# A change to a kernel

A Trainium2 kernel in raw Bass. Each change is traced through the code before it is run; then its result is given, and at the end why.

## The inputs

From the reference program:

~~~python
kernel_name = 'mk_xattn_ffn_d1_seqx_r4_9c85bd'
~~~

The reference program's inputs, by name, type and shape:

~~~text
x: float32 [8, 512, 256]
ctx_1024: float32 [8, 512, 256]
L0_xattn_Wq: float32 [256, 256]
L0_xattn_Wkv: float32 [256, 512]
L0_xattn_Wo: float32 [256, 256]
L0_xattn_rel_bias: float32 [32, 16]
L0_ffn_gate_weight: float32 [32, 256]
L0_ffn_e_score_correction_bias: float32 [32]
L0_ffn_experts_gate_up: float32 [32, 256, 256]
L0_ffn_experts_down: float32 [32, 256, 128]
L0_ffn_shared_gate_w: float32 [256, 256]
L0_ffn_shared_up_w: float32 [256, 256]
L0_ffn_shared_down_w: float32 [256, 256]
~~~

## The kernel

This version passes the check below. Parts that the changes do not touch are left out, as marked.

~~~python
import numpy as np
import concourse.bass as bass
import concourse.mybir as mybir
from contextlib import ExitStack
F32 = mybir.dt.float32
BF16 = mybir.dt.bfloat16
I32 = mybir.dt.int32
U32 = mybir.dt.uint32
ALU = mybir.AluOpType
ACT = mybir.ActivationFunctionType
X = mybir.AxisListType.X
P = 128
B, S, E = 8, 512, 256
H, D = 16, 16
TB = S // P
# ... lines 16 to 25 left out
KQ = len(TERMS) * D
# ... lines 27 to 29 left out
VW = 32
CH = 2 * TB * 4
NS = H * TB
NE, TOPK, NG, TOPG, SCALE = 32, 6, 8, 4, 2.5
GS = NE // NG
FI, SI = 128, 256
REG = B * S + P
# ... lines 37 to 39 left out
NY = TOPK * B * S
SENT = -1e30
class Count:
    def __init__(self, sem, per=1, ahead=2):
        self.sem, self.per, self.ahead = sem, per, ahead
    def value(self, n, part=None):
        return (n + self.ahead) * self.per + (self.per if part is None else part)
def stand_alone(eng, passed):
    eng.sem_inc(passed, 1)
def build(nc, a, out):
    ctx = ExitStack()
    counts = []
    def sem(name):
        return ctx.enter_context(nc.semaphore(name))
    def count(name, per=1, ahead=2):
        c = Count(sem(name), per, ahead)
        counts.append(c)
        return c
    def dram(name, shape, dt):
        return nc.dram_tensor(name, shape, dt, kind="Internal").ap()
# ... lines 60 to 66 stand in the diff
            negmax=dram("negmax", [B, 3, NS, P], BF16),
            x1=dram("x1", [B, P, TB, E], F32),
            base=dram("base", [B, P, TB, E], F32),
            slots=dram("slots", [PADS + P, ROWW], F32),
            tiletab=dram("tiletab", [2, P, 2], I32),
            y=dram("y", [NY, E], F32),
        )
        passed = sem("passed")
        c1, c2 = project_counts(count, sem), attend_counts(count, sem)
        c3, c4, c5 = route_counts(count, sem), expert_counts(count, sem), combine_counts(count, sem)
        with ExitStack() as held:
            ident = held.enter_context(nc.sbuf_tensor("ident", [P, P], F32))
            identb = held.enter_context(nc.sbuf_tensor("identb", [P, P], BF16))
            with (
                nc.sbuf_tensor("near", [P, H, NEAR_W], F32) as near,
                nc.sbuf_tensor("qs", [P, 2, H, S], BF16) as qs,
                nc.sbuf_tensor("ks", [P, 2, H, S], BF16) as ks,
            ):
                tables_out, tables_in = sem("tables_out"), sem("tables_in")
                with (
                    nc.sbuf_tensor("ediag", [H, DIAG], F32) as ediag,
                    nc.sbuf_tensor("krows16", [KS - ROW_MAX, S], BF16) as krows16,
                    nc.sbuf_tensor("fparts", [H, 3, TB * S], BF16) as fparts,
                ):
                    prepare(nc, a, sc, counts, sem, ident, identb, ediag, krows16, fparts, tables_out)
                    project(nc, a, sc, c1, passed, ident, near, tables_out, tables_in, qs, ks, c2)
                attend(nc, a, sc, c2, passed, ident, identb, near, qs, ks)
            with nc.sbuf_tensor("tiles", [1, 2, 2 * P], I32) as tiles:
                with nc.sbuf_tensor("weights", [P, NE * WE], F32) as weights:
                    route(nc, a, sc, c3, passed, ident, tiles, weights, c4["weights"])
                    experts(nc, a, sc, c4, passed, ident, tiles, weights)
            combine(nc, a, sc, c5, out)
def prepare(nc, a, sc, counts, sem, ident, identb, ediag, krows16, fparts, tables_out):
    loaded, dve, pe, act = (sem("prep_" + n) for n in ("loaded", "dve", "pe", "act"))
    with (
        nc.sbuf_tensor("rel", [H, BUCKETS], F32) as rel,
        nc.sbuf_tensor("relmax", [H, 1], F32) as relmax,
        nc.sbuf_tensor("relT", [BUCKETS, H], F32) as relT,
        nc.sbuf_tensor("oh_diag", [BUCKETS, DIAG], F32) as oh_diag,
        nc.sbuf_tensor("oh_far", [BUCKETS, TB * S], F32) as oh_far,
        nc.sbuf_tensor("krows32", [KS - ROW_MAX, S], F32) as krows32,
        nc.sbuf_tensor("frest", [H, 2, TB * S], F32) as frest,
        nc.psum_tensor("pt", [BUCKETS, H], F32) as pt,
        nc.psum_tensor("pd", [H, 512], F32) as pd,
        nc.psum_tensor("pf", [H, TB * S], F32) as pf,
        nc.Block() as block,
    ):
        @block.sync
        def _(sp):
# ... lines 116 to 124 left out
            skewed = bass.AP(tensor=sc["diag"].tensor, offset=0, ap=[[P * (DIAG + P), H], [DIAG + P + 1, P], [1, DIAG]])
            sp.dma_start(skewed, ediag[:, :].rearrange("h (o i) -> h o i", o=1).to_broadcast([H, P, DIAG])).then_inc(tables_out, 16)
# ... lines 127 to 150 left out
            v.tensor_copy(krows16[:, :], krows32[:, :]).then_inc(dve, 1)
        @block.scalar
        def _(s):
            s.wait_ge(pe, 2)
            s.activation(ediag[:, :], pd[:, 0:DIAG], ACT.Exp).then_inc(act, 1)
        @block.tensor
        def _(t):
            t.wait_ge(dve, 3)
            t.transpose(pt[:, :], frest[:, 0, 0:BUCKETS], ident[0:H, 0:H]).then_inc(pe, 1)
            t.wait_ge(dve, 4)
            t.matmul(pd[:, 0:DIAG], relT[:, :], oh_diag[:, :], start=True, stop=True)
            for k in range(TB):
                last = t.matmul(pf[:, k * S:(k + 1) * S], relT[:, :], oh_far[:, k * S:(k + 1) * S], start=True, stop=True)
# ... lines 164 to 170 stand in the diff
        tp=count("pr_tp", 2), xnT=count("pr_xnT", 2), mm=count("pr_mm", 4), part1=count("pr_part1", 4),
        rest=count("pr_rest", 4), part2=count("pr_part2", 4), part3=count("pr_part3", 4),
        vmm=count("pr_vmm", 2), v=count("pr_v", 2),
    )
def project(nc, a, sc, c, passed, ident, near, tables_out, tables_in, qs, ks, c2):
    def pair(name, shape, dt=F32):
        return [es.enter_context(nc.sbuf_tensor(f"pr_{name}{u}", shape, dt)) for u in range(2)]
    with ExitStack() as es:
        wq = es.enter_context(nc.sbuf_tensor("wq", [P, EC, E], F32))
        wkv = es.enter_context(nc.sbuf_tensor("wkv", [P, EC, 2 * E], F32))
# ... lines 181 to 187 stand in the diff
        block = es.enter_context(nc.Block())
        x_rows = a["x"].rearrange("(b t p) e -> b p t e", b=B, t=TB)
        cT_cols = a["ctxT"].rearrange("(c p) (b s) -> b p c s", p=P, b=B)
        parts_d = sc["parts"].rearrange("b k (m p) t s -> b p (k m) (t s)", p=P)
        @block.sync
        def _(sp):
            def load_x(n, u):
                sp.dma_start(x[u][:, :, :], x_rows[bass.ds(n, 1)].rearrange("o p t e -> (o p) t e")).then_inc(c["x_in"][u].sem, 16)
            def load_c(n, u):
                sp.dma_start(cT[u][:, :, :], cT_cols[bass.ds(n, 1)].rearrange("o p c s -> (o p) c s")).then_inc(c["c_in"][u].sem, 16)
            def step(n, u, last):
                if not last:
                    sp.wait_ge(c["xn"].sem, c["xn"].value(n))
                    load_x(n + 2, u)
                sp.wait_ge(c["part3"].sem, c["part3"].value(n))
# ... lines 203 to 210 stand in the diff
            sp.dma_start(wq[:, :, :], a["wq"].rearrange("(c p) e -> p c e", p=P)).then_inc(c["weights"], 16)
            sp.dma_start(wkv[:, :, :], a["wkv"].rearrange("(c p) e -> p c e", p=P)).then_inc(c["weights"], 16)
            load_c(0, 0)
            load_x(1, 1)
            load_c(1, 1)
            sp.wait_ge(tables_out, 80)
            sp.dma_start(near[:, :, :], sc["diag"][:, :, P - 1:P - 1 + NEAR_W].rearrange("h k j -> k h j")).then_inc(tables_in, 16)
            with sp.Fori(0, B // 2 - 1) as it:
                for u in range(2):
# ... lines 220 to 227 stand in the diff
                sp.dma_start(qs[ROW_FAR:KS, u, :, :], sc["far"].rearrange("p k h s -> (p k) h s")).then_inc(c2["rows"], 16)
            sp.wait_ge(tables_in, 16)
            for u in range(2):
                sp.wait_ge(c["parts_out"][u].sem, c["parts_out"][u].value(B // 2 - 1))
# ... lines 232 to 243 stand in the diff
                g.tensor_scalar(var[u][:, :], mv[u][:, :, 1], EPS, None, ALU.add).then_inc(c["rstd"].sem, 1)
                g.wait_ge(c["rstd"].sem, c["rstd"].value(n, 1))
                g.tensor_tensor(rstd[u][:, :], var[u][:, :], half[:, :], ALU.pow).then_inc(c["rstd"].sem, 1)
            with g.Fori(0, B // 2) as it:
                for u in range(2):
                    body(it * 2 + u, u)
        @block.vector
        def _(v):
            def stats(n, u, it):
                v.wait_ge(c["x_in"][u].sem, c["x_in"][u].value(it))
                v.wait_ge(c["rstd"].sem, c["rstd"].value(n - 2))
                v.wait_ge(c["xn"].sem, c["xn"].value(n - 2))
                for t in range(TB):
                    v.bn_stats(st[u][:, t, :], x[u][:, t, :]).then_inc(c["stats"].sem, 1)
                v.wait_ge(c["stats"].sem, c["stats"].value(n, TB))
                stand_alone(v, passed)
                for t in range(TB):
                    v.bn_aggr(mv[u][:, t, :], st[u][:, t, :]).then_inc(c["stats"].sem, 1)
            def normalise(n, u):
                v.wait_ge(c["rstd"].sem, c["rstd"].value(n))
                v.wait_ge(c["tp"].sem, c["tp"].value(n - 2))
                for t in range(TB):
                    v.tensor_scalar(xn[u][:, t, :], x[u][:, t, :], mv[u][:, t, 0:1], rstd[u][:, t:t + 1],
                                    ALU.subtract, ALU.mult).then_inc(c["xn"].sem, 1)
            def split(n, u, it, last):
                v.wait_ge(c["parts_out"][u].sem, c["parts_out"][u].value(it - 1))
                for w in range(4 + 1):
                    if w < 4:
                        v.wait_ge(c["part1"].sem, c["part1"].value(n, w + 1))
                        v.wait_ge(c["part3"].sem, c["part3"].value(n, w - 1))
                        v.tensor_sub(rest[w % 2][:, :], qk[w][:, :], parts[u][:, w, 0, :]).then_inc(c["rest"].sem, 1)
                    if w >= 1:
                        v.wait_ge(c["part2"].sem, c["part2"].value(n, w))
# ... lines 277 to 283 stand in the diff
                if not last:
                    stats(n + 1, 1 - u, it + u)
                split(n, u, it, last)
            with v.Fori(0, B // 2 - 1) as it:
                for u in range(2):
                    body(it * 2 + u, u, it, False)
            body(B - 2, 0, B // 2 - 1, False)
            body(B - 1, 1, B // 2 - 1, True)
        @block.scalar
        def _(s):
            def xnT_out(n, u):
                for i in range(EC):
                    s.wait_ge(c["tp"].sem, c["tp"].value(n, i + 1))
                    s.wait_ge(c["mm"].sem, c["mm"].value(n - 2, 2))
                    s.copy(xnT[u][:, i, :], tp[i][:, :]).then_inc(c["xnT"].sem, 1)
            def body(n, u, it, last):
                s.wait_ge(c["parts_out"][u].sem, c["parts_out"][u].value(it - 1))
                for w in range(4 + 1):
                    if w < 4:
                        s.wait_ge(c["mm"].sem, c["mm"].value(n, w + 1))
                        s.copy(parts[u][:, w, 0, :], qk[w][:, :]).then_inc(c["part1"].sem, 1)
                    if w >= 1:
                        s.wait_ge(c["rest"].sem, c["rest"].value(n, w))
                        s.copy(parts[u][:, w - 1, 1, :], rest[(w - 1) % 2][:, :]).then_inc(c["part2"].sem, 1)
# ... lines 308 to 318 stand in the diff
                    body(it * 2 + u, u, it, False)
            body(B - 2, 0, B // 2 - 1, False)
            body(B - 1, 1, B // 2 - 1, True)
        @block.tensor
        def _(t_):
            def transposes(n, u):
                for i in range(EC):
                    t_.wait_ge(c["xn"].sem, c["xn"].value(n))
                    t_.wait_ge(c["xnT"].sem, c["xnT"].value(n - 1, i + 1))
                    for t in range(TB):
                        last = t_.transpose(tp[i][:, t * P:(t + 1) * P], xn[u][:, t, i * P:(i + 1) * P], ident[:, :])
                    last.then_inc(c["tp"].sem, 1)
            def body(n, u, it, last):
                for w in range(4):
# ... lines 333 to 337 left out
                    t_.wait_ge(c["rest"].sem, c["rest"].value(n - 1, w + 1))
# ... lines 339 to 343 left out
                for k2 in range(2):
                    t_.wait_ge(c["v"].sem, c["v"].value(n - 1, k2 + 1))
                    for k in range(2):
                        kb = 2 * k2 + k
                        for i in range(EC):
                            mm = t_.matmul(vp[k2][:, k, :], cT[u][:, i, kb * P:(kb + 1) * P], wkv[:, i, E:2 * E],
                                           start=(i == 0), stop=(i == EC - 1))
                    mm.then_inc(c["vmm"].sem, 1)
                if not last:
                    transposes(n + 1, 1 - u)
            t_.wait_ge(c["weights"], 32)
            transposes(0, 0)
            with t_.Fori(0, B // 2 - 1) as it:
                for u in range(2):
                    body(it * 2 + u, u, it, False)
            body(B - 2, 0, B // 2 - 1, False)
            body(B - 1, 1, B // 2 - 1, True)
def attend_counts(count, sem):
    return dict(
# ... lines 363 to 369 stand in the diff
        onp=count("at_onp", EC), onT=count("at_onT", EC), wo=count("at_wo", 2), x1=count("at_x1", 2),
    )
NH2 = NS // 2
def score_tiles(k, first):
    if not first:
        return [(1, 2 * k), (1, 2 * k + 1)]
    if k < CH // 4:
        return [(0, NH2 + 4 * k + i) for i in range(4)]
    if k < CH // 2:
        return [(1, 4 * (k - CH // 4) + i) for i in range(4)]
    return [(1, 2 * k), (1, 2 * k + 1)]
AT_MAX, AT_MAX_BACK = CH // 2 - 1, CH // 2 + 1
def second_half_at(first):
    return (CH // 4, CH // 4 + 1, CH // 4 + 2) if first else (0, 2, 3)
AT_O_LAST, AT_ON0, AT_ON1, AT_WO0, AT_WO1 = 4, 6, 8, 10, 11
AT_O = [12, 20, 28]
def load_stacks(sp, sc, qs, ks, loaded, n, odd, half):
    heads = slice(H // 2 * half, H // 2 * (half + 1))
    for i, (qi, ki) in enumerate(TERMS):
        for k, dst, part in ((0, qs, qi), (1, ks, ki)):
            src = sc["parts"][bass.ds(n, 1), k, heads.start * D:heads.stop * D, part, :].rearrange("o (h d) s -> (o d) h s", d=D)
            sp.dma_start(dst[i * D:(i + 1) * D, odd, heads, :], src).then_inc(loaded[half].sem, 16)
def near_range(kb):
    lo, hi = kb * P + NEAR_LO, kb * P + NEAR_LO + NEAR_W
    return max(lo, 0), min(hi, S), max(lo, 0) - lo
def attend(nc, a, sc, c, passed, ident, identb, near, qs, ks):
    with ExitStack() as es:
        def sb(name, shape, dt=F32):
            return es.enter_context(nc.sbuf_tensor("at_" + name, shape, dt))
# ... lines 399 to 405 stand in the diff
        on = sb("on", [P, TB, E])
        onT = sb("onT", [P, EC, S])
        res, x1 = sb("res", [P, TB, E]), sb("x1", [P, TB, E])
        nm, nmr, nmb, nmT = sb("nm", [P, NS]), sb("nmr", [P, 2, NS]), sb("nmb", [P, 3, NS], BF16), sb("nmT", [NH2, 2, 3, P], BF16)
        sp_ = [ps(f"s{i}", [P, S]) for i in range(3)]
        st_ = [ps(f"st{i}", [P, S]) for i in range(3)]
        op = ps("o", [P, S])
        mp = ps("m", [P, TB, P])
        mpb = mp[:, :, :].rearrange("p a b -> p (a b)").bitcast(BF16)
        block = es.enter_context(nc.Block())
        x_rows = a["x"].rearrange("(b t p) e -> b p t e", b=B, t=TB)
        @block.sync
        def _(sp):
            def stacks(n, odd, half):
                load_stacks(sp, sc, qs, ks, c["stack"], n, odd, half)
            def maxima(n, odd, i):
                sp.wait_ge(c["nmT"].sem, c["nmT"].value(n, i + 1))
                sp.dma_start(sc["negmax"][bass.ds(n, 1), :, NH2 * i:NH2 * (i + 1)].rearrange("o t c q -> (o c) t q"),
                             nmT[:, i, :, :]).then_inc(c["nm_out"][i].sem, 16)
# ... lines 425 to 433 stand in the diff
            def residual(n):
# ... lines 435 to 440 stand in the diff
                    stacks(n + 1, 1 - odd, 1)
                if not first:
# ... lines 443 to 459 stand in the diff
            with sp.Fori(0, B // 2 - 2) as it:
                for u in range(2):
                    batch(it * 2 + (1 + u), 1 - u, False, False)
            batch(B - 3, 1, False, False)
            batch(B - 2, 0, False, False, True)
            batch(B - 1, 1, False, True)
            store(B - 1)
            sp.wait_ge(c["x1_out"].sem, c["x1_out"].value(B - 1))
        @block.vector
        def _(v):
            def row_max(n, j):
                v.wait_ge(c["s"].sem, c["s"].value(n, j + 1))
                if j == 0:
# ... lines 473 to 487 left out
            def normalise(n, g):
                v.wait_ge(c["op"].sem, c["op"].value(n, g + 1))
                heads = mp[:, :, :].rearrange("p t (h w) -> p t h w", w=VW)
                v.wait_ge(c["on"].sem, c["on"].value(n, g))
                v.reciprocal(rc[:, :, :], heads[:, :, :, D]).then_inc(c["rc"].sem, 1)
                v.wait_ge(c["rc"].sem, c["rc"].value(n, g + 1))
                v.wait_ge(c["onp"].sem, c["onp"].value(n - 1))
                v.tensor_tensor(on[:, :, 4 * g * D:4 * (g + 1) * D].rearrange("p t (h d) -> p t h d", d=D), heads[:, :, :, 0:D],
                                rc[:, :, :].rearrange("p t (h o) -> p t h o", o=1).to_broadcast([P, TB, 4, D]), ALU.mult).then_inc(c["on"].sem, 1)
# ... lines 497 to 503 left out
            def batch(n, first, last):
                for k in range(CH):
# ... lines 506 to 514 left out
                    if not first and k in (AT_WO0, AT_WO1):
                        add_residual(n - 1, (AT_WO0, AT_WO1).index(k))
                    if k - 1 in AT_O:
                        normalise(n, AT_O.index(k - 1))
# ... lines 519 to 524 left out
            batch(B - 1, False, True)
            normalise(B - 1, 3)
            for i in range(2):
                add_residual(B - 1, i)
        @block.scalar
        def _(s):
            def exp(n, k):
                s.wait_ge(c["pv"].sem, c["pv"].value(n, (k - 4) // 2 + 1))
                for j in range(2):
                    m = 2 * k + j
                    s.wait_ge(c["st"].sem, c["st"].value(n, m + 1))
                    s.activation(pr[k % 4][:, j, :], st_[m % 3][:, :], ACT.Exp).then_inc(c["ex"].sem, 1)
            def o_out(n, g):
# ... lines 538 to 543 stand in the diff
                s.copy(onT[:, i, :], mp[:, :, :].rearrange("p a b -> p (a b)")).then_inc(c["onT"].sem, 1)
            def nmT_out(n, i):
                s.wait_ge(c["nmp"].sem, c["nmp"].value(n, i + 1))
                s.wait_ge(c["nm_out"][i].sem, c["nm_out"][i].value(n - 1))
                s.copy(nmT[:, i, :, :].rearrange("c t q -> c (t q)"), mpb[0:NH2, 0:3 * P]).then_inc(c["nmT"].sem, 1)
            def batch(n, first, last):
# ... lines 550 to 564 stand in the diff
                batch(n, False, False)
            batch(B - 1, False, True)
            o_out(B - 1, 3)
            for i in range(EC):
                onT_out(B - 1, i)
        @block.gpsimd
        def _(g_):
            def batch(n):
                for k in range(CH):
                    g, kb, two = k // 8, k // 2 % TB, k % 2
                    lo, hi, at = near_range(kb)
                    h = 4 * g + 2 * two
# ... lines 577 to 582 stand in the diff
        def _(t):
            def scores(n, odd, j):
                h, qb = j // TB, j % TB
                if j == 0 or j >= 3:
                    t.wait_ge(c["mx"].sem, c["mx"].value(n, max(j - 2, 0)))
                if j in (0, NH2):
                    stack = c["stack"][j // NH2]
                    t.wait_ge(stack.sem, stack.value(n))
                t.matmul(sp_[j % 3][:, :], qs[0:KQ, odd, h, qb * P:(qb + 1) * P], ks[0:KQ, odd, h, :], start=True, stop=True).then_inc(c["s"].sem, 1)
            def chunk(n, odd, k, between):
                g, kb, two = k // 8, k // 2 % TB, k % 2
                if k in (0, CH // 2):
                    nm_in = c["nm_in"][k // (CH // 2)]
                    t.wait_ge(nm_in.sem, nm_in.value(n))
                for j in range(2):
                    h = 4 * g + 2 * two + j
                    if j:
                        between()
                    m = 2 * k + j
                    if m == 0 or m >= 3:
                        t.wait_ge(c["ex"].sem, c["ex"].value(n, max(m - 2, 0)))
                    t.matmul(st_[m % 3][:, :], ks[0:KS, odd, h, kb * P:(kb + 1) * P], qs[0:KS, odd, h, :],
                             start=True, stop=True).then_inc(c["st"].sem, 1)
            def values(n, i):
# ... lines 607 to 613 stand in the diff
                    last = t.matmul(op[32 * hh:32 * hh + VW, :], vt[:, kb, 4 * g + hh, :], pr[k % 4][:, hh % 2, :],
                                    start=(kb == 0), stop=(kb == TB - 1))
                last.then_inc(c["pv"].sem, 1)
            def o_back(n, g, misc_free):
                t.wait_ge(c["o"].sem, c["o"].value(n, g + 1))
                misc_free()
                for q in range(TB):
                    last = t.transpose(mp[:, q, :], o_sb[g % 2][:, q * P:(q + 1) * P], ident[:, :])
                last.then_inc(c["op"].sem, 1)
            def on_back(n, i):
                if i == 0:
                    t.wait_ge(c["on"].sem, c["on"].value(n))
                else:
# ... lines 627 to 648 left out
            def batch(n, odd, first, last):
                for k in range(CH):
                    todo = [] if last else score_tiles(k, first)
                    def one():
                        if todo:
                            ahead, j = todo.pop(0)
                            scores(n + ahead, (odd + ahead) % 2, j)
                    chunk(n, odd, k, one)
                    one()
                    if k == 1 and not first:
                        values(n - 1, CH // 2 - 1)
# ... lines 660 to 666 left out
                    if not first:
# ... lines 668 to 670 left out
                        if k in (AT_ON0, AT_ON1):
                            on_back(n - 1, (AT_ON0, AT_ON1).index(k))
                        if k in (AT_WO0, AT_WO1):
                            project_out(n - 1, (AT_WO0, AT_WO1).index(k))
                    if k == AT_MAX_BACK and not last:
                        maxima_back(n + 1, 0, lambda: t.wait_ge(c["on"].sem, c["on"].value(n, 1)))
                    if k in AT_O:
                        g = AT_O.index(k)
# ... lines 679 to 698 left out
            values(B - 1, CH // 2 - 1)
# ... lines 700 to 704 left out
def route_counts(count, sem):
    return dict(
        once=sem("rt_once"), init=sem("rt_init"), end=sem("rt_end"), pads=sem("rt_pads"), padrow=sem("rt_padrow"),
        tab=sem("rt_tab"), tiles=sem("rt_tiles"), dummy=sem("rt_dummy"),
        x_in=[count(f"rt_x_in{u}", 16) for u in range(2)], base_in=[count(f"rt_base_in{u}", 16) for u in range(2)], base_out=[count(f"rt_base_out{u}", 16) for u in range(2)],
        scat=[count(f"rt_scat{u}", 16 * TB * TOPK, 0) for u in range(2)],
        stats=count("rt_stats", 8), rstd=count("rt_rstd", 2), xn=count("rt_xn", TB), tp=count("rt_tp", 2),
        xT=count("rt_xT", 2), lg=count("rt_lg"), ex=count("rt_ex"), r=count("rt_r", R_STEPS),
        cnt=count("rt_cnt"), up=count("rt_up", TB), silu=count("rt_silu", TB), h=count("rt_h", TB),
        ht=count("rt_ht", TB), hT=count("rt_hT", TB), dn=count("rt_dn", TB), base=count("rt_base", TB), rows=count("rt_rows", TB),
    )
R_STEPS = 46
def route(nc, a, sc, c, passed, ident, tiles, weights, weights_in):
    with ExitStack() as es:
        def sb(name, shape, dt=F32):
            return es.enter_context(nc.sbuf_tensor("rt_" + name, shape, dt))
        def pair(name, shape, dt=F32):
            return [sb(f"{name}{u}", shape, dt) for u in range(2)]
        def ps(name, shape, dt=F32):
            return es.enter_context(nc.psum_tensor("rt_" + name, shape, dt))
        gate, wsh, wsd = sb("gate", [P, EC, NE]), sb("wsh", [P, EC, 2 * SI]), sb("wsd", [P, SI // P, E])
        ebias, earlier, regions = sb("ebias", [P, NE]), sb("earlier", [P, NG, NG]), sb("regions", [P, NE])
        before, ones = sb("before", [P, P], BF16), sb("ones", [P, P], BF16)
        before32, half = sb("before32", [P, P]), sb("half", [P, TB])
        x, xn, rows, xT = pair("x", [P, TB, E]), pair("xn", [P, TB, E]), pair("rows", [P, TB, TOPK, ROWW]), pair("xT", [P, EC, S])
        st, mv, var, rstd = pair("st", [P, TB, 6]), pair("mv", [P, TB, 2]), pair("var", [P, TB]), pair("rstd", [P, TB])
        base = pair("base", [P, TB, E])
        slots = pair("slots", [P, TB, TOPK], U32)
        ex, sig, sfc = sb("ex", [P, TB, NE]), sb("sig", [P, TB, NE]), sb("sfc", [P, TB, NE])
        gmax, gcmp, geq, rank = sb("gmax", [P, TB, NG]), sb("gcmp", [P, TB, NG, NG]), sb("geq", [P, TB, NG, NG]), sb("rank", [P, TB, NG])
        cand, left, top = sb("cand", [P, TB, NE + 8]), sb("left", [P, TB, NE + 8]), sb("top", [P, TB, 8])
        sel, selb, wgt = sb("sel", [P, TB, NE]), sb("selb", [P, TB, NE], BF16), sb("wgt", [P, TB, NE])
        wsum, winv = sb("wsum", [P, TB]), sb("winv", [P, TB])
        cnt, key, ktop = sb("cnt", [P, TB + 1, NE]), sb("key", [P, TB, NE]), sb("ktop", [P, TB, 8])
        hit, dst = sb("hit", [P, TB, TOPK, NE]), sb("dst", [P, TB, TOPK], I32)
        sg, h, hT = pair("sg", [P, SI]), pair("h", [P, SI]), pair("hT", [P, SI // P, P])
        padrow, padidx = sb("padrow", [P, ROWW]), sb("padidx", [P, NE], I32)
        ends, starts, ntile = sb("ends", [P, NE]), sb("starts", [P, NE]), sb("ntile", [P, NE])
        nti, zero = sb("nti", [P, NE], I32), sb("zero", [P, NE])
        index, ind, ind2 = sb("index", [P, 2]), sb("ind", [P, 2, NE]), sb("ind2", [P, 2, NE])
        num, start, tab_i = sb("num", [P, 2]), sb("start", [P, 2]), sb("tab_i", [P, 2, 2], I32)
        tp = [ps(f"tp{i}", [P, S]) for i in range(EC)]
# ... lines 747 to 759 left out
        def pad(eng, experts):
            with eng.Fori(experts.start // 4, experts.stop // 4) as e4:
                for e in range(4):
                    at = eng.value_load(padidx[0:1, bass.ds(e4 * 4 + e, 1)], min_val=0, max_val=PADS - P)
                    eng.dma_start(sc["slots"][bass.ds(at, P), :], padrow[:, :]).then_inc(c["pads"], 16)
        @block.sync
        def _(sp):
            def load(n, u):
                sp.dma_start(x[u][:, :, :], sc["x1"][bass.ds(n, 1)].rearrange("o p t e -> (o p) t e")).then_inc(c["x_in"][u].sem, 16)
# ... lines 769 to 773 left out
            def load_base(n, u):
                sp.dma_start(base[u][:, :, :], sc["x1"][bass.ds(n, 1)].rearrange("o p t e -> (o p) t e")).then_inc(c["base_in"][u].sem, 16)
            def store_base(n, u, it):
                sp.wait_ge(c["base"].sem, c["base"].value(n))
                sp.dma_start(sc["base"][bass.ds(n, 1)].rearrange("o p t e -> (o p) t e"), base[u][:, :, :]).then_inc(c["base_out"][u].sem, 16)
            def body(n, u, it, first, last):
# ... lines 780 to 787 left out
                part = bass.ds(n * (NE // B * WE), NE // B * WE)
                sp.dma_start(weights[:, part], a["experts"][:, part]).then_inc(weights_in, 16)
# ... lines 790 to 807 left out
        def _(g):
            init = c["init"]
            g.memset(half[:, :], -0.5).then_inc(init, 1)
            g.memset(ones[:, :], 1.0).then_inc(init, 1)
# ... lines 812 to 818 left out
            g.iota(index[:, :], [[1, 2]], base=0, channel_multiplier=2, allow_small_or_imprecise_dtypes=True).then_inc(init, 1)
            g.wait_ge(init, 10)
            g.memset(padrow[:, E + 1:E + 2].bitcast(I32), 1 << 20).then_inc(c["padrow"], 1)
            def norm(n, u):
# ... lines 823 to 826 left out
                g.tensor_tensor(rstd[u][:, :], var[u][:, :], half[:, :], ALU.pow).then_inc(c["rstd"].sem, 1)
            def body(n, u, it, first, last):
# ... lines 829 to 831 left out
                for t in range(TB):
                    for j in range(TOPK):
                        g.indirect_dma_start(sc["slots"], bass.IndirectOffsetOnAxis(ap=slots[u][:, t, j:j + 1], axis=0),
# ... lines 835 to 843 left out
        def _(v):
# ... lines 845 to 847 left out
            def stats(n, u, it):
                v.wait_ge(c["x_in"][u].sem, c["x_in"][u].value(it))
                v.wait_ge(c["xn"].sem, c["xn"].value(n - 2))
                for t in range(TB):
                    v.bn_stats(st[u][:, t, :], x[u][:, t, :]).then_inc(c["stats"].sem, 1)
                v.wait_ge(c["stats"].sem, c["stats"].value(n, TB))
                stand_alone(v, passed)
                for t in range(TB):
                    v.bn_aggr(mv[u][:, t, :], st[u][:, t, :]).then_inc(c["stats"].sem, 1)
# ... lines 857 to 872 left out
            def choose(n, u, it, between):
# ... lines 874 to 931 left out
                step(lambda: v.tensor_tensor(hit[:, :, :, :], hit[:, :, :, :],
                                             wgt[:, :, :].rearrange("p t (o e) -> p t o e", o=1).to_broadcast([P, TB, TOPK, NE]), ALU.mult),
                     lambda: v.tensor_scalar(dst[:, :, :], dst[:, :, :], float(S * TOPK), None, ALU.add))
# ... lines 935 to 962 left out
            v.tensor_scalar(num[:, :], index[:, :], 0.5, None, ALU.mult).then_inc(c["init"], 1)
# ... lines 964 to 971 left out
            step(lambda: v.tensor_tensor(ind[:, :, :], i3(index[:, :]), e3(ends[:, :]), ALU.is_ge))
# ... lines 973 to 976 left out
            step(lambda: v.tensor_sub(start[:, :], index[:, :], start[:, :]))
# ... lines 978 to 987 left out
        def _(s):
            def xT_out(n, u):
                for i in range(EC):
                    s.wait_ge(c["tp"].sem, c["tp"].value(n, i + 1))
                    s.wait_ge(c["up"].sem, c["up"].value(n - 2))
                    s.copy(xT[u][:, i, :], tp[i][:, :]).then_inc(c["xT"].sem, 1)
            def copy_rows(n, u, it, t):
# ... lines 995 to 998 left out
                s.copy(rows[u][:, t, :, 0:E], xn[u][:, t:t + 1, :].to_broadcast([P, TOPK, E])).then_inc(c["rows"].sem, 1)
            def shared(n, t):
# ... lines 1001 to 1004 left out
                if t:
                    s.wait_ge(c["ht"].sem, c["ht"].value(n, t))
                    s.wait_ge(c["dn"].sem, c["dn"].value(n, t - 2))
                    s.copy(hT[(t - 1) % 2][:, :, :], hp[:, 0:SI // P, :]).then_inc(c["hT"].sem, 1)
# ... lines 1009 to 1026 left out
        def _(t_):
# ... lines 1028 to 1059 left out
            def counts(n):
# ... lines 1061 to 1063 left out
                t_.matmul(lp[:, 2, :, :].rearrange("p t e -> p (t e)"), ones[:, :], flat, start=True, stop=True).then_inc(c["cnt"].sem, 1)
# ... lines 1065 to 1095 left out
XR = 16
YR = 8
WE = (EC * 2 * FI) + E
def expert_counts(count, sem):
    def each(name, per=1, ahead=2, ring=2):
        return [count(f"ex_{name}{u}", per, ahead) for u in range(ring)]
    return dict(
        weights=sem("ex_weights"), x_in=each("x_in", 16, ring=XR), y_out=each("y_out", 16, 0, YR),
# ... lines 1104 to 1106 left out
def experts(nc, a, sc, c, passed, ident, tiles, weights):
    with ExitStack() as es:
# ... lines 1109 to 1137 left out
        def entry(eng, which, n, top):
            return eng.value_load(tiles[0:1, which, bass.ds(n, 1)], min_val=0, max_val=top)
        @block.sync
        def _(sp):
            def load(n, u):
                sp.dma_start(x[u][:, :], sc["slots"][bass.ds(entry(sp, 0, n, PADS), P), :]).then_inc(c["x_in"][u].sem, 16)
# ... lines 1144 to 1151 left out
        def _(g):
            def body(u, it, at, first, last):
                g.wait_ge(step("y", u).sem, at("y", u))
                stand_alone(g, passed)
                g.indirect_dma_start(sc["y"], bass.IndirectOffsetOnAxis(ap=x[u][:, E + 1:E + 2].bitcast(U32), axis=0),
# ... lines 1157 to 1161 left out
        def _(s):
            def hT_out(v, at, first):
# ... lines 1164 to 1166 left out
                s.copy(hT[v % 2][:, :], hp[v % 2][:, 0:P]).then_inc(step("hT", v).sem, 1)
            def xT_out(v, at):
                s.wait_ge(step("tp", v).sem, at("tp", v))
                s.copy(xT[v % 2][:, :, :], tp_[v % 2]).then_inc(step("xT", v).sem, 1)
# ... lines 1171 to 1198 left out
        def _(t):
# ... lines 1200 to 1206 left out
            def down(v, at, w, first):
# ... lines 1208 to 1210 left out
                t.matmul(dp[v % 2][:, 0:E], hT[v % 2][:, :], weights[:, bass.ds(w + EC * 2 * FI, E)],
# ... lines 1212 to 1216 left out
            def body(u, it, at, first, last):
                held[u] = weights_of(it * U + u)
                t.wait_ge(step("xT", u).sem, at("xT", u))
                for i in range(EC):
                    mm = t.matmul(up[u % 2][:, 0:2 * FI], xT[u % 2][:, i, :],
                                  weights[:, bass.ds(held[u] + i * 2 * FI, 2 * FI)], start=(i == 0), stop=(i == EC - 1))
# ... lines 1223 to 1233 left out
            t.wait_ge(c["weights"], 16 * B)
# ... lines 1235 to 1241 left out
def combine_counts(count, sem):
    def each(name):
        return [count(f"co_{name}{u}", 16) for u in range(CR)]
    return dict(base_in=each("base_in"), y_in=each("y_in"), yp_in=each("yp_in"), out=each("out"),
                add=count("co_add", TOPK), addp=count("co_addp", TOPK))
def combine(nc, a, sc, c, out):
    U = CR
    with ExitStack() as es:
# ... lines 1250 to 1255 left out
        def _(sp):
            def load(it, u):
                n = it * U + u
                for k, tiles in ((c["y_in"], slice(0, CV)), (c["yp_in"], slice(CV, TB))):
                    sp.dma_start(y[u][:, tiles, :, :].rearrange("p t j e -> p t (j e)"),
                                 y_rows[bass.ds(n, 1), :, tiles].rearrange("o p t e -> (o p) t e")).then_inc(k[u].sem, 16)
            def load_base(it, u):
                sp.dma_start(acc[u][:, :, :], sc["base"][bass.ds(it * U + u, 1)].rearrange("o p t e -> (o p) t e")).then_inc(c["base_in"][u].sem, 16)
# ... lines 1264 to 1272 left out
        def _(s):
            with s.Fori(0, B // U) as it:
                for u in range(U):
                    for k in (c["add"], c["addp"]):
                        s.wait_ge(k.sem, k.value(it * U + u))
                    s.dma_start(out_rows[bass.ds(it * U + u, 1)].rearrange("o p t e -> (o p) t e"), acc[u][:, :, :]).then_inc(c["out"][u].sem, 16)
# ... lines 1279 to 1296 left out
def shape_constants():
    bucket = np.searchsorted(BUCKET_STARTS, np.arange(S), side="right") - 1
# ... lines 1299 to 1301 left out
    u = np.arange(S)[None, :] - P * np.arange(TB)[:, None]
    far = np.where(u < NEAR_LO, BUCKETS - 1, np.where(u >= NEAR_LO + NEAR_W, BUCKETS // 2 - 1, -1)).reshape(-1)
    onehot_far = (far[None, :] == np.arange(BUCKETS)[:, None]).astype(np.float32)
    blocks = (np.arange(S)[None, :] // P == np.arange(TB)[:, None]).astype(np.float32)
    krows = np.concatenate([np.ones((3, S), np.float32), blocks, blocks, blocks])
    g = np.arange(NG)
    return dict(
        eye=np.eye(P, dtype=np.float32), onehot_diag=onehot_diag, onehot_far=onehot_far, krows=krows,
        before=np.triu(np.ones((P, P), np.float32), 1),
        earlier=np.broadcast_to((g[None, :] < g[:, None]).astype(np.float32).reshape(1, -1), (P, NG * NG)).copy(),
        regions=np.broadcast_to(np.arange(NE, dtype=np.float32)[None, :] * REG, (P, NE)).copy(),
    )
def arrays_of(i):
# ... lines 1315 to 1318 left out
    return dict(
        x=t(n("x").reshape(B * S, E)), ctxT=t(n("ctx_1024").reshape(B * S, E).T),
# ... lines 1321 to 1329 left out
def kernel(**inputs):
# ... lines 1331 to 1335 left out
    out = nc.dram_tensor("out", (B * S, E), F32, kind="ExternalOutput").ap()
    build(nc, a, out)
    r = run_bass_kernel_spmd(nc, [{"in_" + k: v for k, v in arrays.items()}], core_ids=[0])
    return r.results[0]["out"].reshape(B, S, E)
~~~

## The check

Each version is built for the chip and then run in the instruction-level simulator with its race detector on. The run must end, and the outputs must be finite and agree with the reference within bounds. A version can fail by a data race, a semaphore race, a deadlock, NaN or inf, wrong values, a read of memory that it has not written, or a refusal by the build. The simulator fills memory that was never written with NaN and refuses most reads of bytes that still belong to an earlier tile.

## Change 1, to the kernel above

~~~diff
--- before.py
+++ after.py
@@ -60,7 +60,7 @@
     with ctx:
         sc = dict(
             parts=dram("parts", [B, 2, E, 3, S], BF16),
-            v=dram("v", [B, P, TB, H, VW], F32),
+            v=dram("v", [B, P, H // 4, TB, 4 * D], F32),
             diag=dram("diag", [H, P, DIAG + P], F32),
             krows=dram("krows", [KS - ROW_MAX, S], BF16),
             far=dram("far", [3, TB, H, S], BF16),
@@ -164,7 +164,7 @@
             last.then_inc(pe, 1)
 def project_counts(count, sem):
     return dict(
-        weights=sem("pr_weights"), ones=sem("pr_ones"),
+        weights=sem("pr_weights"), half=sem("pr_half"),
         x_in=[count(f"pr_x_in{u}", 16) for u in range(2)], c_in=[count(f"pr_c_in{u}", 16) for u in range(2)],
         parts_out=[count(f"pr_parts_out{u}", 16) for u in range(2)], v_out=[count(f"pr_v_out{u}", 16) for u in range(2)],
         stats=count("pr_stats", 8), rstd=count("pr_rstd", 2), xn=count("pr_xn", TB),
@@ -181,7 +181,7 @@
         half = es.enter_context(nc.sbuf_tensor("half", [P, TB], F32))
         x, xn, xnT, cT = pair("x", [P, TB, E]), pair("xn", [P, TB, E]), pair("xnT", [P, EC, S]), pair("cT", [P, EC, S])
         st, mv, var, rstd = pair("st", [P, TB, 6]), pair("mv", [P, TB, 2]), pair("var", [P, TB]), pair("rstd", [P, TB])
-        parts, vt, rest = pair("parts", [P, 4, 3, S], BF16), pair("vt", [P, TB, H, VW]), pair("rest", [P, S])
+        parts, vt, rest = pair("parts", [P, 4, 3, S], BF16), pair("vt", [P, H // 4, TB, 4 * D]), pair("rest", [P, S])
         tp = [es.enter_context(nc.psum_tensor(f"pr_tp{i}", [P, S], F32)) for i in range(EC)]
         qk = [es.enter_context(nc.psum_tensor(f"pr_qk{i}", [P, S], F32)) for i in range(4)]
         vp = [es.enter_context(nc.psum_tensor(f"pr_vp{i}", [P, 2, E], F32)) for i in range(2)]
@@ -203,8 +203,7 @@
                 sp.dma_start(parts_d[bass.ds(n, 1)].rearrange("o p w s -> (o p) w s"),
                              parts[u][:, :, :, :].rearrange("p w t s -> p w (t s)")).then_inc(c["parts_out"][u].sem, 16)
                 sp.wait_ge(c["v"].sem, c["v"].value(n))
-                sp.dma_start(sc["v"][bass.ds(n, 1)].rearrange("o p k h w -> (o p) (k h w)"),
-                             vt[u][:, :, :, :].rearrange("p k h w -> p (k h w)")).then_inc(c["v_out"][u].sem, 16)
+                sp.dma_start(sc["v"][bass.ds(n, 1)].rearrange("o p g k w -> (o p) g k w"), vt[u][:, :, :, :]).then_inc(c["v_out"][u].sem, 16)
                 if not last:
                     load_c(n + 2, u)
             load_x(0, 0)
@@ -220,8 +219,7 @@
                     step(it * 2 + u, u, False)
             step(B - 2, 0, True)
             sp.wait_ge(c["parts_out"][0].sem, c["parts_out"][0].value(0))
-            for half in range(2):
-                load_stacks(sp, sc, qs, ks, c2["stack"], 0, 0, half)
+            load_stacks(sp, sc, qs, ks, c2["stack"], 0, 0, 0)
             step(B - 1, 1, True)
             for u in range(2):
                 sp.dma_start(ks[ROW_MAX:KS, u, :, :], sc["krows"].rearrange("r (o s) -> r o s", o=1).to_broadcast([KS - ROW_MAX, H, S])).then_inc(c2["rows"], 16)
@@ -232,12 +230,8 @@
                 sp.wait_ge(c["v_out"][u].sem, c["v_out"][u].value(B // 2 - 1))
         @block.gpsimd
         def _(g):
-            for u in range(2):
-                g.memset(vt[u][:, :, :, :], 0.0).then_inc(c["ones"], 1)
-            g.memset(half[:, :], -0.5).then_inc(c["ones"], 1)
-            g.wait_ge(c["ones"], 3)
-            for u in range(2):
-                g.memset(vt[u][:, :, :, D:D + 1], 1.0).then_inc(c["ones"], 1)
+            g.memset(half[:, :], -0.5).then_inc(c["half"], 1)
+            g.wait_ge(c["half"], 1)
             def body(n, u):
                 g.wait_ge(c["stats"].sem, c["stats"].value(n))
                 stand_alone(g, passed)
@@ -277,7 +271,6 @@
                         v.tensor_sub(parts[u][:, w - 1, 2, :], rest[(w - 1) % 2][:, :], parts[u][:, w - 1, 1, :]).then_inc(c["part3"].sem, 1)
                     if w == 2 and not last:
                         normalise(n + 1, 1 - u)
-            v.wait_ge(c["ones"], 5)
             stats(0, 0, 0)
             normalise(0, 0)
             def body(n, u, it, last):
@@ -308,11 +301,10 @@
                 s.wait_ge(c["v_out"][u].sem, c["v_out"][u].value(it - 1))
                 for i in range(2):
                     s.wait_ge(c["vmm"].sem, c["vmm"].value(n, i + 1))
-                    s.copy(vt[u][:, 2 * i:2 * i + 2, :, 0:D],
-                           vp[i][:, :, :].rearrange("p k (h d) -> p k h d", h=H)).then_inc(c["v"].sem, 1)
+                    s.copy(vt[u][:, :, 2 * i:2 * i + 2, :],
+                           vp[i][:, :, :].rearrange("p k (g w) -> p g k w", w=4 * D)).then_inc(c["v"].sem, 1)
                 if not last:
                     xnT_out(n + 1, 1 - u)
-            s.wait_ge(c["ones"], 5)
             xnT_out(0, 0)
             with s.Fori(0, B // 2 - 1) as it:
                 for u in range(2):
@@ -363,7 +355,7 @@
         once=sem("at_once"), rows=sem("at_rows"),
         stack=[count(f"at_stack{i}", 16 * 2 * len(TERMS)) for i in range(2)], res=count("at_res", 16),
         nm_out=[count(f"at_nm_out{i}", 16) for i in range(2)], nm_in=[count(f"at_nm_in{i}", 16) for i in range(2)], x1_out=count("at_x1_out", 16),
-        v_in=[count(f"at_v_in{g}", 16) for g in range(4)],
+        v_in=count("at_v_in", 16), v=count("at_v", H // 4), v_ones=sem("at_v_ones"),
         s=count("at_s", NS), mx=count("at_mx", NS, 3), nm=count("at_nm", 10), nmp=count("at_nmp", 2), nmT=count("at_nmT", 2),
         st=count("at_st", 2 * CH), ex=count("at_ex", 2 * CH), mul=count("at_mul", CH), pv=count("at_pv", CH // 2),
         o=count("at_o", 4), op=count("at_op", 4), rc=count("at_rc", 4), on=count("at_on", 4),
@@ -399,7 +391,7 @@
         def ps(name, shape, dt=F32):
             return es.enter_context(nc.psum_tensor("at_" + name, shape, dt))
         wo = sb("wo", [P, EC, E])
-        vt = sb("vt", [P, TB, H, VW])
+        vc, vt = sb("vc", [P, H // 4, TB, 4 * D]), sb("vt", [P, TB, H, VW])
         pr = [sb(f"pr{i}", [P, 2, S]) for i in range(4)]
         o_sb = [sb(f"o{i}", [P, S]) for i in range(2)]
         rc = sb("rc", [P, TB, 4])
@@ -425,9 +417,8 @@
                 sp.wait_ge(c["nm_out"][i].sem, c["nm_out"][i].value(n))
                 sp.dma_start(qs[ROW_MAX:ROW_FAR, odd, H // 2 * i:H // 2 * (i + 1), :].rearrange("t h s -> t (h s)"),
                              sc["negmax"][bass.ds(n, 1), :, NH2 * i:NH2 * (i + 1)].rearrange("o t c q -> (o t) (c q)")).then_inc(c["nm_in"][i].sem, 16)
-            def v_group(n, g):
-                sp.dma_start(vt[:, :, 4 * g:4 * g + 4, :].rearrange("p k h w -> p k (h w)"),
-                             sc["v"][bass.ds(n, 1), :, :, 4 * g:4 * g + 4, :].rearrange("o p k h w -> (o p) k (h w)")).then_inc(c["v_in"][g].sem, 16)
+            def values_in(n):
+                sp.dma_start(vc[:, :, :, :], sc["v"][bass.ds(n, 1)].rearrange("o p g k w -> (o p) g k w")).then_inc(c["v_in"].sem, 16)
             def store(n):
                 sp.wait_ge(c["x1"].sem, c["x1"].value(n))
                 sp.dma_start(sc["x1"][bass.ds(n, 1)].rearrange("o p t e -> (o p) t e"), x1[:, :, :]).then_inc(c["x1_out"].sem, 16)
@@ -435,6 +426,9 @@
                 sp.wait_ge(c["x1"].sem, c["x1"].value(n - 1))
                 sp.dma_start(res[:, :, :], x_rows[bass.ds(n, 1)].rearrange("o p t e -> (o p) t e")).then_inc(c["res"].sem, 16)
             def batch(n, odd, first, last, before_last=False):
+                if not last:
+                    sp.wait_ge(c["v"].sem, c["v"].value(n))
+                    values_in(n + 1)
                 maxima(n, odd, 1)
                 if not last:
                     sp.wait_ge(c["st"].sem, c["st"].value(n - 1))
@@ -443,17 +437,13 @@
                     store(n - 1)
                 residual(n)
                 if not last:
-                    for g in range(4):
-                        sp.wait_ge(c["pv"].sem, c["pv"].value(n, 4 * g + 4))
-                        v_group(n + 1, g)
-                        if g == 2:
-                            maxima(n + 1, 1 - odd, 0)
-                        if g == 1 and not before_last:
-                            sp.wait_ge(c["st"].sem, c["st"].value(n, CH))
-                            stacks(n + 2, odd, 0)
+                    if not before_last:
+                        sp.wait_ge(c["st"].sem, c["st"].value(n, CH))
+                        stacks(n + 2, odd, 0)
+                    maxima(n + 1, 1 - odd, 0)
             sp.dma_start(wo[:, :, :], a["wo"].rearrange("(c p) e -> p c e", p=P)).then_inc(c["once"], 16)
-            for g in range(4):
-                v_group(0, g)
+            values_in(0)
+            stacks(0, 0, 1)
             maxima(0, 0, 0)
             stacks(1, 1, 0)
             batch(0, 0, True, False)
@@ -538,6 +528,10 @@
                 s.wait_ge(c["pv"].sem, c["pv"].value(n, 4 * g + 4))
                 s.wait_ge(c["op"].sem, c["op"].value(n, g - 1))
                 s.copy(o_sb[g % 2][:, :], op[:, :]).then_inc(c["o"].sem, 1)
+            def v_out(n, g):
+                if g == 0:
+                    s.wait_ge(c["v_in"].sem, c["v_in"].value(n))
+                s.copy(vt[:, :, 4 * g:4 * g + 4, 0:D], vc[:, g, :, :].rearrange("p k (h d) -> p k h d", d=D)).then_inc(c["v"].sem, 1)
             def onT_out(n, i):
                 s.wait_ge(c["onp"].sem, c["onp"].value(n, i + 1))
                 s.wait_ge(c["wo"].sem, c["wo"].value(n - 1))
@@ -550,15 +544,21 @@
                 for k in range(CH):
                     if not first and k == 2:
                         o_out(n - 1, 3)
+                        v_out(n, 3)
                     if not first and k in (AT_ON0 + 1, AT_ON1 + 1):
                         onT_out(n - 1, (AT_ON0 + 1, AT_ON1 + 1).index(k))
                     if k in (10, 18, 26):
                         o_out(n, (10, 18, 26).index(k))
+                        if not last:
+                            v_out(n + 1, (10, 18, 26).index(k))
                     if k == second_half_at(first)[2]:
                         nmT_out(n, 1)
                     if not last and k == AT_MAX_BACK + 1:
                         nmT_out(n + 1, 0)
                     exp(n, k)
+            s.wait_ge(c["v_ones"], 2)
+            for g in range(4):
+                v_out(0, g)
             nmT_out(0, 0)
             batch(0, True, False)
             with s.Fori(1, B - 1) as n:
@@ -577,6 +577,9 @@
                     g_.wait_ge(c["ex"].sem, c["ex"].value(n, 2 * k + 2))
                     g_.tensor_tensor(pr[k % 4][:, :, lo:hi], pr[k % 4][:, :, lo:hi], near[:, h:h + 2, at:at + hi - lo],
                                      ALU.mult).then_inc(c["mul"].sem, 1)
+            g_.memset(vt[:, :, :, D:VW], 0.0).then_inc(c["v_ones"], 1)
+            g_.wait_ge(c["v_ones"], 1)
+            g_.memset(vt[:, :, :, D:D + 1], 1.0).then_inc(c["v_ones"], 1)
             with g_.Fori(0, B) as n:
                 batch(n)
         @block.tensor
@@ -607,7 +610,7 @@
                 g, kb = i // TB, i % TB
                 t.wait_ge(c["mul"].sem, c["mul"].value(n, 2 * i + 2))
                 if kb == 0:
-                    t.wait_ge(c["v_in"][g].sem, c["v_in"][g].value(n))
+                    t.wait_ge(c["v"].sem, c["v"].value(n, g + 1))
                     t.wait_ge(c["o"].sem, c["o"].value(n, g))
                 for hh in range(4):
                     k = 2 * i + hh // 2
~~~

### Trace

1. The diff, hunk by hunk.
- `sc["v"]` goes from [B, P, TB, H, VW] to [B, P, 4, TB, 64].
- Semaphore `pr_ones` becomes `pr_half`.
- Project `vt` pair becomes [P, 4, TB, 64].
- Project's V store uses a four-dim pattern.
- Project preloads only half 0 of batch 0's stacks.
- The gpsimd memsets of project `vt` go, and so do the `ones` waits on vector and scalar.
- Project's V evacuation copy is regrouped.
- `at_v_in` shrinks from four counts to one; `at_v` (per 4) and `at_v_ones` are new.
- Attend gains `vc`, 4 KiB per partition.
- SP: `values_in` replaces `v_group`; the batch order changes; `stacks(0, 0, 1)` moves here.
- Scalar gains `v_out`; gpsimd sets the ones columns of attend's `vt`; PE waits on `v`.

2. V layout in project. The copy for i writes `vt[u][:, :, 2 * i:2 * i + 2, :]`, shape [128, 4, 2, 64], from `vp[i]` seen as "p k (g w) -> p g k w" with w=64, also [128, 4, 2, 64]. Column e = 16h + d becomes g = h//4 and w = 16(h%4) + d. PE puts kb = 2*k2 + k in `vp[k2][:, k, :]`, so i=0 fills kb 0,1 and i=1 fills kb 2,3. All 1024 floats of `vt[u]` are written, so no unwritten byte reaches the store. ScalarE may read PSUM; each `vp` is 2 KiB, one bank.

3. Could the four-dim DMA be illegal? Both sides are [128, 4, 4, 64] with partitions in dim 0, and the later steps 256, 64, 1 stay inside a 1024-element row. The Trainium skill's DMA rule forbids later dims that step partitions, and none do. The last dim is contiguous, 256 B runs. How many dims the builder takes is not printed; both sides are fully contiguous beyond dim 0 and can merge to one run. No printed line gives a refusal.

4. The removed `ones` waits. They ordered the memsets of project `vt` against the scalar copies. The memsets are gone. `half` is read only by gpsimd's `pow`, and gpsimd itself executes `g.wait_ge(c["half"], 1)` after the one increment. Vector's `stats(0, 0, 0)` still waits `x_in`; scalar's `xnT_out(0, 0)` still waits `tp`. Nothing they touch was written by the removed block.

5. Ones columns in attend. gpsimd writes `vt[:, :, :, D:VW]` with 0 (`v_ones` 1), waits 1, then writes column D with 1.0 (`v_ones` 2). Scalar waits `v_ones` 2 before `v_out(0, g)`, each of which raises `v`. PE waits `v` before reading, so the gpsimd writes are ordered through scalar. Columns 0:D come from the copies, and `v_out` never touches D:VW, so the ones survive all batches.

6. `v_out` operand shapes and index. Destination `vt[:, :, 4g:4g+4, 0:D]` is [128, 4, 4, 16]; source `vc[:, g, :, :]` split by d is [128, 4, 4, 16]. Head 4g + hh takes w = 16hh + d, which matches step 2. PE reads `vt[:, kb, 4 * g + hh, :]`.

7. Values of `at_v`. The existing waits for n-2 and n-1 at n=0 presuppose a starting value of ahead*per, here 8. Prologue: four increments, 12 = value(0). Batch 0 at k=10, 18, 26 gives groups 0,1,2 of batch 1: 15. Batch 1 at k=2 runs `v_out(1, 3)`: 16 = value(1). Middle n=4: groups 0-2 in batch 3, group 3 in batch 4 at k=2. Last, n=7: `not last` blocks groups for batch 8, while `v_out(7, 3)` still runs because it depends only on `not first`. PE's value(n, g+1) is always supplied.

8. Does the copy overwrite V still in use? `v_out(n + 1, g)` follows `o_out(n, g)`, which waits `pv` value(n, 4g+4), the last matmul of group g. For g=3, `o_out(n-1, 3)` waits pv(n-1, 16) immediately before `v_out(n, 3)`. That closes the write-after-read.

9. One buffer `vc`. `values_in(n + 1)` is issued after `c["v"].value(n)`, that is after all four copies of batch n. Scalar's wait on `v_in` value(n+1) comes at k=10, and groups 1 to 3 follow on the same queue. Only one `v_in` DMA is in flight at a time: `values_in(1)` needs v(0), which needs v_in(0) observed. The skill's warning about two DMAs sharing a semaphore does not bite.

10. Deadlock at the new SP wait. SP batch n waits v(n), scalar batch n at k=2. That needs pv(n-1, 16), issued by PE at k==1 of batch n through `values(n - 1, 15)`. PE reaches k==1 needing nm_in[0](n), issued at SP's batch n-1 tail, and stack[0](n+1), issued just before that. Neither needs the new wait. `maxima(n, odd, 1)` now follows the wait, but nmT_out(n, 1) is at k=3 (k=10 in batch 0), later on scalar than k=2 anyway. Scalar at k=10 waits v_in(n+1), issued before `maxima`. No cycle.

11. The tail: SP waits st(n, 32), reached at PE k=15, then `maxima(n+1, 1-odd, 0)` waits nmT(n+1, 1), produced by scalar at k=18. `store` and `residual` before it need x1(n-1), from k=10, 11 work. PE k=15..18 needs stack[1](n+1) at k=16, issued ahead of these, and nm_in[1](n) likewise. Scalar at k=18 needs only v_in(n+1), already issued. No cycle.

12. Removed `pv` waits on SP: did they guard anything? `maxima(n+1, 1-odd, 0)` writes max rows of `qs` heads 0-7 read by st matmuls of batch n-1. SP has passed v(n), hence pv(n-1, 16), hence every earlier PE matmul; the skill states matmuls complete in program order. `stacks(n+2, odd, 0)` overwrites heads 0-7 used at k=0..15 of batch n: st(n, 32) covers exactly those, and scores(n) ran earlier. Closed by `sp.wait_ge(c["st"].sem, c["st"].value(n, CH))`.

13. Moved `stacks(0, 0, 1)`. Its source was finished under project's `parts_out` waits. PE waits stack[1].value(0) at j=32, batch 0 k=0. The next increments of stack[1], `stacks(1, 1, 1)`, follow `maxima(0, 0, 1)`, which needs nmT(0, 2), hence the scores with j≥32, hence that wait already passed. For stack[0], `stacks(2, 0, 0)` follows st(0, 32) at k=15, while scores(1, 0) waited at k=8. No mixed increments.

14. Space: project shrinks by 8 KiB and attend grows by 4 KiB; the growth is small. Semaphores fall by one in attend. New names do not collide in the printed code.

15. Weighing. Each new access has an order. The riskiest is the single `vc` refilled while group 3 is still to be copied a batch later, closed by `sp.wait_ge(c["v"].sem, c["v"].value(n))`. The remaining doubt is the builder's treatment of the four-dim DMA. The forecast is a pass.

Verdict before the run: it passes the check (chance of passing: 88 in 100).

### Result

The version passed the check.

## Why change 1 passed

A near version deadlocked:

~~~text
DeadlockException: Deadlock detected!
simulate(): machine quiescent with 22 timeline(s) still parked — deadlock:
  core 0 I-1090: parked on SemWait { wait: SyncWait { sync_type: semaphore, id: 140, ant_name: Some("at_nmT"), wait_mode: sem_ge_imm, wait_value: Some(6), wait_reg: None }, receive_overhead_ns: 0 }
  core 0 I-1669: parked on SemWait { wait: SyncWait { sync_type: semaphore, id: 136, ant_name: Some("at_s"), wait_mode: sem_ge_imm, wait_value: Some(206), wait_reg: None }, receive_overhead_ns: 7 }
[cut]
~~~

From that version to this one:

~~~diff
--- before.py
+++ after.py
@@ -427,4 +427,7 @@
                 sp.dma_start(res[:, :, :], x_rows[bass.ds(n, 1)].rearrange("o p t e -> (o p) t e")).then_inc(c["res"].sem, 16)
             def batch(n, odd, first, last, before_last=False):
+                if not last:
+                    sp.wait_ge(c["v"].sem, c["v"].value(n))
+                    values_in(n + 1)
                 maxima(n, odd, 1)
                 if not last:
@@ -435,6 +438,4 @@
                 residual(n)
                 if not last:
-                    sp.wait_ge(c["v"].sem, c["v"].value(n))
-                    values_in(n + 1)
                     if not before_last:
                         sp.wait_ge(c["st"].sem, c["st"].value(n, CH))
~~~

The near version stops in batch 0, where ScalarE sends the second half of the maxima only at k=10: `second_half_at(True)[2]` is CH // 4 + 2 with CH = 32. In that same step it first runs `o_out(0, 0)` and `v_out(1, 0)`, and `v_out(1, 0)` waits for `v_in` of batch 1. So SP must issue `values_in(1)` before it blocks in `maxima(0, 0, 1)`. The passing version does: `sp.wait_ge(c["v"].sem, c["v"].value(n))` is met for n=0 by the four prologue copies, and `values_in(n + 1)` stands ahead of `maxima(n, odd, 1)`.

The near version put those lines after `residual(n)`. The message's `at_nmT` wait for 6 is (0 + 2) * 2 + 2, the wait in `maxima(0, 0, 1)`, likely I-1090 on SP. ScalarE cannot reach `nmT_out(0, 1)`, because `v_out(1, 0)` wants the load queued behind that wait. The `at_s` wait for 206 is (1 + 2) * 64 + 14, likely `row_max(1, 13)` on VectorE: PE stops in chunk 11 for an exp after k=9, with tile 12 as its last score.

In later batches `nmT_out(n, 1)` is at k=3, ahead of `v_out` at k=10, so the cycle through `nmT_out(n, 1)` is batch 0's. The deciding rule, a cycle of waits across in-order queues, comes from the code and the message.

On a chip. No chip run of this version is shown, and a pass in the simulator leaves that open.

The trace in hindsight. The forecast was right. Step 10 decided it: it put `nmT_out` of batch 0 at k=10, noted that ScalarE there waits for `v_in(n+1)`, and closed the cycle with "issued before `maxima`", exactly the order the near version lacked. Step 15 ranked the refill of `vc` as riskiest; that access is ordered, as step 9 shows, but the order in step 10 was the tighter place. Step 11's "Scalar at k=18 needs only v_in(n+1)" is too narrow: there `o_out(n, 1)` also waits on `pv` and `op`, `nmT_out(n + 1, 0)` waits on `nmp` and `nm_out`, and the `v_in` wait itself is at k=10. The pass settles the doubt in steps 3 and 15 about the builder and the four-dim DMA. Some findings lean on lines that are left out: the starting value in step 7 is inferred from the waits, and the "no cycle" of steps 10 and 11 and the chain from the scores to `nmT` in step 13 pass through PE and VectorE lines that are not printed. Step 3 is right that the dims are contiguous, but whether the builder merges them is not printed.

To carry over. When a load moves to one DMA whose consumer sits on an in-order queue ahead of another signal, check in the first batch's special schedule that the load is issued before its issuer waits for that signal.
